# A change to a kernel

A Trainium2 kernel in raw Bass. Each change is traced through the code before it is run; then its result is given, and at the end why.

## The inputs

From the reference program:

~~~python
kernel_name = 'mk_gnn_resnorm_d1_gnn_r8_930787'
_drawn_inputs = setup_inputs
def setup_inputs(seed: int=0):
    np.random.seed(seed)
    _w = jnp.asarray
    def _rec_inputs():
        import jax
        import jax.numpy as jnp
        _gk = jax.random.key(seed)
        x = -0.0003713 + 1 * jax.random.normal(jax.random.fold_in(_gk, 1), (6250, 128), jnp.float32)
        _s = jax.random.randint(jax.random.fold_in(_gk, 2), (100000,), 0, 6250, jnp.int32)
        _d = jax.random.randint(jax.random.fold_in(_gk, 3), (100000,), 0, 6250, jnp.int32)
        _loop = jnp.arange(6250, dtype=jnp.int32)
        src = jnp.concatenate([_s, _d, _loop])
        dst = jnp.concatenate([_d, _s, _loop])
        _o = jnp.argsort(dst, stable=True)
        src = src[_o]
        dst = dst[_o]
        edge_attr_128 = 0.000189758 + 1.00013 * jax.random.normal(jax.random.fold_in(_gk, 11), (206250, 128), jnp.float32)
        return (x, src, dst, edge_attr_128)
    x, src, dst, edge_attr_128 = _rec_inputs()
    def _L0_gnn_setup():
        import jax, jax.numpy as jnp
        import numpy as np
        EPS = 1e-05
        key = jax.random.key(seed)
        ks = jax.random.split(key, 10)
        N, E, D = (12500, 50000, 128)
        H = 2 * D
        x = jax.random.normal(ks[0], (N, D), dtype=jnp.float32)
        edge_index = jax.random.randint(ks[1], (2, E), 0, N, dtype=jnp.int64)
        edge_attr = jax.random.normal(ks[2], (E, D), dtype=jnp.float32)
        s = 1.0 / np.sqrt(D)
        W1 = jax.random.uniform(ks[3], (D, H), jnp.float32, -s, s)
        b1 = jnp.zeros((H,), jnp.float32)
        W2 = jax.random.uniform(ks[4], (H, D), jnp.float32, -1.0 / np.sqrt(H), 1.0 / np.sqrt(H))
        b2 = jnp.zeros((D,), jnp.float32)
        ln_w = jnp.ones((D,), jnp.float32)
        ln_b = jnp.zeros((D,), jnp.float32)
        gn_w = jnp.ones((D,), jnp.float32)
        gn_b = jnp.zeros((D,), jnp.float32)
        gn_ms = jnp.ones((D,), jnp.float32)
        return {'x': x, 'edge_index': edge_index, 'edge_attr': edge_attr, 'W1': W1, 'b1': b1, 'W2': W2, 'b2': b2, 'ln_w': ln_w, 'ln_b': ln_b, 'gn_w': gn_w, 'gn_b': gn_b, 'gn_ms': gn_ms}
    _L0_gnn_all = _L0_gnn_setup()
    _L0_gnn_in = {k: v for k, v in _L0_gnn_all.items() if k in ('W1', 'b1', 'W2', 'b2', 'ln_w', 'ln_b', 'gn_w', 'gn_b', 'gn_ms')}
    del _L0_gnn_all
    return {'x': x, 'src': src, 'dst': dst, 'edge_attr_128': edge_attr_128, 'L0_gnn_W1': _L0_gnn_in['W1'], 'L0_gnn_b1': _L0_gnn_in['b1'], 'L0_gnn_W2': _L0_gnn_in['W2'], 'L0_gnn_b2': _L0_gnn_in['b2'], 'L0_gnn_ln_w': _L0_gnn_in['ln_w'], 'L0_gnn_ln_b': _L0_gnn_in['ln_b'], 'L0_gnn_gn_w': _L0_gnn_in['gn_w'], 'L0_gnn_gn_b': _L0_gnn_in['gn_b'], 'L0_gnn_gn_ms': _L0_gnn_in['gn_ms']}
def setup_inputs(seed=0):
    import zlib
    import numpy as np
    out = dict(_drawn_inputs(seed))
    spreads = {'L0_gnn_b1': (0.0, 0.8),
     'L0_gnn_b2': (0.0, 0.8),
     'L0_gnn_ln_w': (1.0, 0.6),
     'L0_gnn_ln_b': (0.0, 0.8),
     'L0_gnn_gn_w': (1.0, 0.2),
     'L0_gnn_gn_b': (0.0, 0.1),
     'L0_gnn_gn_ms': (1.0, 0.2)}
    factors = {}
    for name, (base, spread) in spreads.items():
        noise = np.random.default_rng([zlib.crc32(name.encode()), seed]).standard_normal(out[name].shape)
        drawn = base * np.exp(spread * noise) if base else spread * noise
        out[name] = jnp.asarray(drawn.astype(out[name].dtype))
    for name, factor in factors.items():
        out[name] = (out[name] * factor).astype(out[name].dtype)
    return out
~~~

## The kernel

This version passes the check below. Parts that the changes do not touch are left out, as marked.

~~~python
from contextlib import ExitStack
import concourse.bass as bass
from concourse import mybir
ALU = mybir.AluOpType
ACT = mybir.ActivationFunctionType
F32 = mybir.dt.float32
F32R = mybir.dt.float32r
BF16 = mybir.dt.bfloat16
I32 = mybir.dt.int32
I16 = mybir.dt.int16
AX_X = mybir.AxisListType.X
P = 128
EPS = 1e-5
TILES = 16
GROUP = P * TILES
WINDOW = 80
HALF = TILES // 2
HALVES = 6
PLACES = 3
GPC = 3
HPC = 2 * GPC
PAD = 1.0e6
PAIR = 2
STRIDE = 16
CHUNK = 250
PAIRS = CHUNK // PAIR
BATCH = 25
BATCHES = PAIRS // BATCH
BP = BATCH + 1
MARKED = 3
BANK = 5
BANKS = PAIRS // BANK
BPB = BATCH // BANK
# ... lines 34 to 39 stand in the diff
BLOCK = 4
def gnn_kernel(nc, x, src, dst, edge_attr, W1, b1, W2, b2, ln_w, ln_b, gn_w, gn_b, gn_ms, out):
    N, D = x.shape
    E = src.shape[0]
    H = W1.shape[1]
    HC = H // P
    FULL = E // GROUP
    REST = E - FULL * GROUP
    REST_P, REST_E = REST // TILES, REST % TILES
    GROUPS = FULL + 1
    CHUNKS = N // CHUNK
    LEAD = (FULL // GPC) - CHUNKS
    LEAD0 = 2
    assert D == P and REST and REST_E > HALF and GROUPS <= P and FULL == (LEAD + CHUNKS) * GPC + 1
    assert CHUNKS * CHUNK == N and CHUNKS % 2 == 1 and LEAD > LEAD0 + 3
    PASSES = -(-N // WINDOW)
    NT = -(-N // P)
    LAST = N - (NT - 1) * P
    BLOCKS = (NT - 1) // BLOCK
# ... lines 59 to 74 stand in the diff
        def psum(name, shape, dt=F32):
            return ctx.enter_context(nc.psum_tensor(name, shape, dt))
        def sem(name):
            return ctx.enter_context(nc.semaphore(name))
        edges = sb("edges", [P, HALVES, HALF * D])
        onehot = sb("onehot", [P, PLACES, HALF * WINDOW])
        counts = sb("counts", [P, NT, CHUNK], F32R)
        x_hi = sb("x_hi", [P, NT, D], F32R)
        x_lo = sb("x_lo", [P, NT, D], F32R)
        LW = P * BP
        KW = KEYS * BP
        pool_m = sb("pool_m", [P, max(2 * NT * D, MARKED * (LW + KW))], BF16)
        mark_lo = [pool_m[:, s * (LW + KW):s * (LW + KW) + LW].rearrange("p (v n) -> p v n", n=BP)
                   for s in range(MARKED)]
        mark_key = [pool_m[:, s * (LW + KW) + LW:(s + 1) * (LW + KW)].rearrange("p (v n) -> p v n", n=BP)
                    for s in range(MARKED)]
# ... lines 91 to 98 stand in the diff
        stats = behind_f[:, 9 * NT:9 * NT + 6 * CHUNKS].rearrange("p (c s) -> p c s", s=6)
        values = sb("values", [P, P, BP], BF16)
        pair_row = values[:, :, :].rearrange("p v n -> p (v n)")[:, 0:NPAIR + 7].bitcast(I16)
        agg = sb("agg", [P, N + WINDOW])
# ... lines 103 to 109 stand in the diff
        gelu = behind_f[:, 12 * NT + 1:12 * NT + 1 + 2 * BLOCK * P].rearrange("p (u n) -> p u n", u=2)
        w1 = sb("w1", [P, H])
        w2 = sb("w2", [P, HC, D])
        b1c = sb("b1c", [P, HC])
        par = sb("par", [P, 6])
        B2, LNW, LNB, GNW, GNB, GNM = range(6)
        iota_f = sb("iota_f", [P, P])
        prow_i = sb("prow_i", [P, 1], I32)
# ... lines 118 to 136 stand in the diff
        turned_lo = sb("turned_lo", [P, BATCHES, BP], BF16)
        turned_key = sb("turned_key", [P, BATCHES, BP], BF16)
        ident = sb("ident", [P, P])
# ... lines 140 to 142 left out
        hi = sb("hi", [P, 1])
        base_f = lo_f
        base_i = sb("base_i", [1, P], I32)
# ... lines 146 to 152 stand in the diff
        pass_base = sb("pass_base", [P, 1])
        mv = sb("mv", [P, 2])
        st = sb("st", [P, 24])
        banks = [psum(f"bank{i}", [P, 512]) for i in range(8)]
        cps = banks[0:RING]
        eps = [b[0:WINDOW, 0:D] for b in banks[3:6]]
        turned_sum = [b[:, D:D + WINDOW] for b in banks[3:6]]
        turn_ps, sps = banks[6], banks[7]
        KEY0, LO0 = 0, P
# ... lines 162 to 173 stand in the diff
        x_high = sem("x_high")
        consts_ready = sem("consts_ready")
        setup = sem("setup")
# ... lines 177 to 191 left out
        tile_staged = sem("tile_staged")
        row_staged = sem("row_staged")
        gathers_begun = sem("gathers_begun")
        begins_loaded = sem("begins_loaded")
        near_loaded = sem("near_loaded")
        prep = sem("prep")
# ... lines 198 to 243 left out
        edge_full = edge_attr[0:FULL * GROUP, :].rearrange("(g p j) d -> g p (j d)", p=P, j=TILES)
        rest0 = FULL * GROUP
        edge_rest = edge_attr[rest0:rest0 + REST_P * TILES, :].rearrange("(p j) d -> p (j d)", j=TILES)
# ... lines 247 to 253 stand in the diff
            for k in range(2):
                more = min(HALF, REST_E - k * HALF) * D
                eng.dma_start(edges[0:REST_P, u0 + k, :], edge_rest[:, k * HD:(k + 1) * HD]).then_inc(loaded, 16)
# ... lines 257 to 260 left out
        def _(sp):
            sp.wait_ge(rows_padded, 2)
            sp.dma_start(rows_i[0:FULL, :], dst_full).then_inc(dst_loaded, 16)
            sp.dma_start(rows_i[FULL:GROUPS, 0:REST], dst_rest).then_inc(dst_loaded, 16)
# ... lines 265 to 267 left out
            with sp.Fori(0, LEAD + CHUNKS) as r:
                for u in range(HPC):
                    load(r * GPC + u // 2, u % 2, u, r * HPC + (u + 1))
            for k in range(2):
                load(FULL - 1, k, k, 2 * (FULL - 1) + k + 1)
            sp.wait_ge(halves_free, 2 * FULL + 2)
# ... lines 274 to 277 left out
            def load_group(g, n):
# ... lines 279 to 281 left out
                for to, a in ((edge_dst, dst), (edge_src, src)):
                    v = a[0:FULL * GROUP].rearrange("(g p j) -> g p j", p=P, j=TILES)
# ... lines 284 to 287 left out
            with sp.If(sp.value_load(flag_i[0:1, 0:1], min_val=0, max_val=1) > 0):
                with sp.Fori(0, PASSES) as w:
                    with sp.Fori(0, FULL) as g:
                        load_group(g, w * GROUPS + g)
                    general(w * GROUPS + FULL)
                    load_rest(sp, 0, group_loaded)
                    for to, a in ((edge_dst, dst), (edge_src, src)):
                        whole = a[rest0:rest0 + REST_P * TILES].rearrange("(p j) -> p j", j=TILES)
                        more = a[rest0 + REST_P * TILES:E].rearrange("(a j) -> a j", a=1)
                        sp.dma_start(to[0:REST_P, :], whole).then_inc(group_loaded, 16)
                        sp.dma_start(to[REST_P:REST_P + 1, 0:REST_E], more).then_inc(group_loaded, 16)
            sp.wait_ge(agg_ready, 1)
            sp.dma_start(xs[:, 0:NT - 1, :], x[0:(NT - 1) * P, :].rearrange("(t p) d -> p t d", p=P)
                         ).then_inc(xs_loaded, 16)
            sp.dma_start(xs[0:LAST, NT - 1, :], x[(NT - 1) * P:N, :]).then_inc(xs_loaded, 16)
            out_blocks = out[0:BLOCKS * BLOCK * P, :].rearrange("(k t p) d -> k p t d", p=P, t=BLOCK)
            with sp.Fori(0, BLOCKS) as k:
                sp.wait_ge(out_ready, BLOCK * (k + 1))
                sp.dma_start(out_blocks[k, :, :, :], xs[:, bass.ds(k * BLOCK, BLOCK), :]).then_inc(out_stored, 16)
            sp.wait_ge(out_ready, NT)
            sp.dma_start(out[(NT - 1) * P:N, :], xs[0:LAST, NT - 1, :]).then_inc(out_stored, 16)
            sp.wait_ge(out_stored, 16 * (BLOCKS + 1))
        @block.gpsimd
        def _(pool):
            pool.iota(iota_i[:, :], [[1, P]], base=0, channel_multiplier=0)
# ... lines 313 to 315 left out
            pool.iota(pair_i[:, :], [[PAIR * PAIRS, CHUNKS + 1]], base=0, channel_multiplier=PAIR)
            pool.memset(ones_b[:, :], 1.0)
            pool.memset(ones[:, :], 1.0).then_inc(consts_ready, 1)
            for s, places in ((halves_free, HALVES), (sums_copied, 3), (sums_turned, 3), (edges_added, 3),
                              (banks_done, CREDIT), (chunk_summed, 1), (chunk_added, 1)):
# ... lines 321 to 343 stand in the diff
                    pool.wait_ge(group_loaded, (n + 1) * 128)
                    pool.sem_inc(gathers_begun, 1)
                    for j in range(TILES):
                        pool.indirect_dma_start(edges[:, 2 + j // HALF, (j % HALF) * D:(j % HALF + 1) * D], None, x,
                                                bass.IndirectOffsetOnAxis(edge_src[:, j:j + 1], 0)
# ... lines 349 to 376 stand in the diff
            act.dma_start(w2[:, :, :], W2.rearrange("(c p) d -> p c d", p=P)).then_inc(weights_loaded, 16)
            for c in range(HC):
# ... lines 379 to 385 left out
            def three_copies(r):
                for j in range(GPC):
                    copy_sums(r * GPC + j, j)
            def copy_keys(c):
                act.wait_ge(marks_ready, c * BATCHES)
                act.wait_ge(keys_turned, c + 1)
                for at, to in ((LO0, turned_lo), (KEY0, turned_key)):
                    nc.scalar.copy(to[:, :, 0:BATCH], turn_ps[:, at:at + PAIRS].rearrange("p (b n) -> p b n", n=BATCH)
# ... lines 394 to 406 stand in the diff
                    act.wait_ge(banks_done, c * BANKS + (k + 1 + CREDIT))
                    nodes = BANK * PAIR
                    nc.scalar.copy(counts[:, :, k * nodes:(k + 1) * nodes].rearrange("p q n -> p n q"),
                                   cps[k % RING][:, 0:nodes * NT].rearrange("p (n q) -> p n q", q=NT)
                                   ).then_inc(banks_free, 1)
                    if k in (9, 17, 24):
                        j = (9, 17, 24).index(k)
                        copy_sums(c * GPC + (LEAD * GPC + j), j)
                    if k == KEYS_AT:
                        copy_keys(c + 1)
            with act.Fori(0, CHUNKS) as c:
                copy_chunk(c)
            copy_sums(FULL - 1, 0)
            copy_sums(FULL, 1)
            act.wait_ge(mode_ready, 1)
            with act.If(act.value_load(flag_i[0:1, 0:1], min_val=0, max_val=1) > 0):
                with act.Fori(0, PASSES * GROUPS) as n:
# ... lines 424 to 431 left out
            with act.Fori(0, CHUNKS // 2) as it:
                for u in range(2):
                    relu(u, it * 2 + (u + 1))
            relu(0, CHUNKS)
            for k, a in enumerate((st[:, 4:5], st[:, 9:10])):
# ... lines 437 to 439 left out
            def activate(k, u, free, width):
                if free is not None:
                    act.wait_ge(out_turned, free)
                nc.scalar.activation(gelu[:, u, 0:width], h[:, bass.ds(k * (BLOCK * P), width)],
# ... lines 444 to 447 left out
            with act.Fori(1, BLOCKS // 2) as it:
# ... lines 449 to 454 left out
        def _(pe):
            def search(steps):
                for i in steps:
                    pe.wait_ge(below_ready, i + 1)
                    for c in range(i % 2 * SEARCH, min(CHUNKS, (i % 2 + 1) * SEARCH)):
                        at = (c - i % 2 * SEARCH) * PAIRS
                        last = nc.tensor.matmul(turn_ps[0:PAIRS, c:c + 1], below[:, i % 2, at:at + PAIRS],
# ... lines 462 to 464 left out
            search(range(0, DST_AT + 2))
            pe.wait_ge(consts_ready, 2)
            pe.wait_ge(diag_ready, 1)
            for k in range(2):
                last = nc.tensor.matmul(sps[:, k * P:(k + 1) * P], ones[:, :], diag[:, k, :],
# ... lines 470 to 472 left out
            rows = rows_f.rearrange("g (p j) -> g p j", j=TILES)
            for j in range(TILES):
                last = nc.tensor.transpose(banks[j // 4][:, (j % 4) * P:(j % 4 + 1) * P], rows[:, :, j], ident[:, :])
                if j % 4 == 3:
                    last.then_inc(turned, 1)
            search(range(DST_AT + 2, 2 * SETS))
            def sum_tiles(u, s, k, first, tiles):
                oh = onehot[:, u % PLACES, :].rearrange("p (j w) -> p j w", w=WINDOW)
# ... lines 481 to 495 left out
            def three_groups(r, first=False):
                for j in range(GPC):
                    for k in range(2):
                        u = 2 * j + k
                        begin_half(r * GPC + j, k, edge_loaded[u], r * 16 + 16)
                        sum_tiles(u, j, k, None, range(HALF))
                    if not (first and j == 0):
# ... lines 503 to 509 stand in the diff
                for at, rows in ((LO0, lo_f), (KEY0, node_f)):
# ... lines 511 to 516 stand in the diff
                    b = k // BPB
                    if k % BPB == 0:
                        pe.wait_ge(marks_ready, c * BATCHES + (b + 1))
# ... lines 520 to 527 left out
                    if k < BANKS - 1:
                        t = k * tiles
                        u = t // HALF
                        g = c * GPC + (LEAD * GPC + u // 2)
                        if t % HALF == 0:
                            begin_half(g, u % 2, edge_loaded[u], (c + LEAD) * 16 + 16)
# ... lines 534 to 541 left out
                for q in range(NT):
                    for part in (x_hi, x_lo):
                        last = nc.tensor.matmul(sps[:, 0:CHUNK], part[:, q, :], counts[:, q, :],
                                                start=(q == 0 and part is x_hi), stop=(q == NT - 1 and part is x_lo))
                last.then_inc(chunk_summed, 1)
            pe.wait_ge(x_split, NT // PIECE)
            with pe.Fori(0, CHUNKS) as c:
                count_chunk(c)
            for g, loaded, count in ((FULL - 1, edge_loaded, (LEAD + CHUNKS) * 16 + 16), (FULL, None, 64)):
                for k in range(2):
                    u = 2 * (g - FULL + 1) + k
                    begin_half(g, k, loaded[u] if loaded else tail_loaded, count)
                    sum_tiles(u, g - FULL + 1, k, None, range(HALF))
                turn_sums(g - 1, (g - 1) % 3)
            turn_sums(FULL, 1)
# ... lines 557 to 559 left out
            with pe.If(pe.value_load(flag_i[0:1, 0:1], min_val=0, max_val=1) > 0):
                with pe.Fori(0, PASSES * GROUPS) as n:
                    pe.wait_ge(group_marked, n + 1)
                    pe.wait_ge(group_gathered, (n + 1) * (16 * TILES))
                    for i in range(4):
                        oh = onehot[:, i % 2, :].rearrange("p (j w) -> p j w", w=WINDOW)
# ... lines 566 to 574 left out
            def up(c, u, free):
                if free is not None:
                    pe.wait_ge(hidden_ready, free)
                for k in range(HC):
                    last = nc.tensor.matmul(zps[u][:, k, 0:CHUNK], w1[:, k * P:(k + 1) * P],
                                            agg[:, bass.ds(c * CHUNK, CHUNK)], start=True, stop=True,
# ... lines 581 to 595 left out
            with pe.Fori(0, (CHUNKS - 3) // 2) as it:
# ... lines 597 to 599 left out
            down(0, CHUNKS * HC, CHUNKS - 2)
            for k in range(2):
                pe.wait_ge(mean_in, k + 1)
                nc.tensor.matmul(turn_ps[:, k:k + 1], ones[:, :], st[:, k:k + 1],
# ... lines 604 to 614 left out
            with pe.Fori(1, BLOCKS // 2) as it:
# ... lines 616 to 621 left out
        def _(dve):
            steps = [0]
            def link(ins, chain, count):
                count[0] += 1
                ins.then_inc(chain, 1)
# ... lines 627 to 636 stand in the diff
            link(dve.memset(hi[:, :], 0.0), setup, steps)
            dve.wait_ge(consts_ready, 1)
# ... lines 639 to 644 stand in the diff
            link(dve.tensor_scalar(tile_end[:, :], tile_end_i[:, :], 1.0 / PAIR, None, ALU.mult), setup, steps)
            def search(i):
                if i >= 2:
                    dve.wait_ge(below_used, i - 1)
                v = range(i % 2 * SEARCH * PAIRS, min(NPAIR, (i % 2 + 1) * SEARCH * PAIRS))
                dve.tensor_scalar(below[:, i % 2, 0:len(v)], pair_row[:, v[0]:v[-1] + 1],
                                  tile_end[:, i // 2:i // 2 + 1], None, ALU.is_gt).then_inc(below_ready, 1)
            for i in range(0, DST_AT):
                search(i)
            link(dve.memset(rows_f[96:P, :], 0.0), setup, steps)
# ... lines 655 to 660 stand in the diff
            link(dve.tensor_tensor(rows_f[0:GROUPS, REST:GROUP], rows_f[0:GROUPS, REST:GROUP],
                                   pad_f[0:GROUPS, :], ALU.add), setup, steps)
            dve.engine_nop().then_inc(rows_ready, 1)
            search(DST_AT + 1)
            link(dve.tensor_reduce(lo[0:GROUPS, :], rows_f[0:GROUPS, :], AX_X, ALU.min), setup, steps)
            assert steps[0] == ROWS_READ
            link(dve.tensor_tensor(hi[:, :], hi[:, :], lo[:, :], ALU.subtract), setup, steps)
            dve.tensor_scalar(diag[:, 0, :], ident[:, :], lo[:, 0:1], None, ALU.mult)
            dve.tensor_scalar(diag[:, 1, :], ident[:, :], hi[:, 0:1], None, ALU.mult).then_inc(diag_ready, 1)
            search(DST_AT + 2)
            search(DST_AT + 3)
# ... lines 672 to 674 left out
            link(dve.tensor_reduce(wide[:, 0:1], sps[:, P:2 * P], AX_X, ALU.max), setup, steps)
            for q in range(TILES // 4):
                dve.wait_ge(turned, q + 1)
                dve.tensor_tensor(dst_cols[:, q * 4:q * 4 + 4, :],
                                  banks[q][:, :].rearrange("p (j g) -> p j g", g=P)[:, :, 0:GROUPS],
                                  base_f[:, 0:GROUPS].rearrange("p (a g) -> p a g", a=1).to_broadcast([P, 4, GROUPS]),
                                  ALU.subtract).then_inc(setup, 1)
            steps[0] += TILES // 4
            dve.wait_ge(setup, steps[0])
            window = iota_f[:, 0:WINDOW].rearrange("p (a w) -> p a w", a=1).to_broadcast([P, HALF, WINDOW])
            def mark(g, k, j):
                dve.wait_ge(halves_free, g * 2 + (k + HALVES + 1 - PLACES))
                oh = onehot[:, (2 * j + k) % PLACES, :].rearrange("p (j w) -> p j w", w=WINDOW)
                dve.tensor_tensor(oh, window, dst_cols[:, k * HALF:(k + 1) * HALF, bass.ds(g, 1)
                                                       ].to_broadcast([P, HALF, WINDOW]),
                                  ALU.is_equal).then_inc(onehot_ready, 1)
            def base_of(g):
                return dve.value_load(base_i[0:1, bass.ds(g, 1)], min_val=0, max_val=N - 1)
            def add(g, s, base, chunks=None):
# ... lines 694 to 697 left out
                at = agg[:, bass.ds(base, WINDOW)]
                dve.tensor_tensor(at, at, turned_sum[s], ALU.add).then_inc(edges_added, 1)
            def three_groups(r, first=False):
                for j in range(GPC):
                    mark(r * GPC + j, 0, j)
                    if not first:
                        add(r * GPC + (j - GPC), j, base_of(r * GPC + (j - GPC)))
                    mark(r * GPC + j, 1, j)
            def split_x(i):
                at = bass.ds(i * PIECE, PIECE)
                dve.tensor_tensor(x_lo[:, at, :], xs[:, at, :], x_hi[:, at, :].bitcast(F32), ALU.subtract
# ... lines 709 to 723 stand in the diff
            split_x(0)
# ... lines 725 to 756 stand in the diff
                if b == 0:
                    dve.wait_ge(keys_ready, c * 2 + 2)
                if b < BATCHES - MARKED:
# ... lines 760 to 762 left out
                for rows, to, n in ((turned_lo, mark_lo, P), (turned_key, mark_key, KEYS)):
                    last = dve.tensor_tensor(to[b % MARKED], values[:, 0:n, :],
                                             rows[:, b:b + 1, :].to_broadcast([P, n, BP]), ALU.is_equal)
                last.then_inc(marks_ready, 1)
            stage_tile(0)
            with dve.Fori(2, LEAD - 2) as r:
# ... lines 769 to 779 stand in the diff
                mark_batch(c, 0)
                mark(g, 0, 0)
                base = base_of(g - GPC)
                mark_batch(c, 1)
                add(g - GPC, 0, base, chunks)
# ... lines 785 to 787 left out
            def rest(c, before, groups):
                g = c * GPC + LEAD * GPC
# ... lines 790 to 793 left out
                add(g + (1 - GPC), 1, base, c + 1)
# ... lines 795 to 798 left out
                add(g + (2 - GPC), 2, base)
                mark(g + 2, 0, 2)
                make_keys(c + 1)
                mark(g + 2, 1, 2)
            def add_chunk(c, groups):
                dve.wait_ge(chunk_summed, c + 2)
                dve.wait_ge(edges_added, groups + 3)
                at = agg[:, bass.ds(c * CHUNK, CHUNK)]
                dve.tensor_tensor(at, at, sps[:, 0:CHUNK], ALU.add).then_inc(chunk_added, 1)
            head(0, None)
            rest(0, None, None)
            with dve.Fori(1, CHUNKS) as c:
                head(c, c)
                rest(c, c - 1, c * GPC + (LEAD * GPC - 2))
            for g in (FULL - 1, FULL):
                mark(g, 0, g % GPC)
                add(g - 3, (g - 3) % 3, base_of(g - 3), CHUNKS)
                mark(g, 1, g % GPC)
            add_chunk(CHUNKS - 1, FULL - 2)
            dve.wait_ge(chunk_added, CHUNKS + 1)
            for g in range(FULL - 2, GROUPS):
                add(g, g % 3, base_of(g))
            dve.wait_ge(edges_added, GROUPS + 3)
            steps = [0]
            def step(ins):
                link(ins, norm, steps)
            step(dve.memset(st[:, 20:21], 0.0))
            step(dve.tensor_reduce(st[0:PAIRS, 20:21], covered[0:PAIRS, :], AX_X, ALU.add))
            dve.engine_nop().then_inc(cover_in, 1)
            dve.wait_ge(cover_summed, 1)
            step(dve.tensor_scalar(wide[:, 1:2], sps[:, 0:1], float(E), None, ALU.not_equal))
            step(dve.tensor_scalar(wide[:, 0:1], wide[:, 0:1], float(WINDOW), None, ALU.is_ge))
# ... lines 831 to 833 left out
            with dve.If(dve.value_load(flag_i[0:1, 0:1], min_val=0, max_val=1) > 0):
                dve.memset(agg[:, :], 0.0).then_inc(agg_clear, 1)
                dve.memset(pass_base[:, :], -float(WINDOW)).then_inc(agg_clear, 1)
                dve.wait_ge(agg_clear, 2)
                with dve.Fori(0, PASSES) as w:
                    dve.tensor_scalar(pass_base[:, :], pass_base[:, :], float(WINDOW), None, ALU.add
# ... lines 840 to 842 left out
                    with dve.Fori(0, GROUPS) as g:
                        n = w * GROUPS + g
                        dve.memset(edge_dst[:, :], -1)
                        dve.memset(edge_src[:, :], 0).then_inc(slots_clear, 1)
                        dve.wait_ge(group_loaded, (n + 1) * 128)
                        dve.tensor_scalar(edge_dst_f[:, :], edge_dst[:, :], pass_base[:, 0:1], None, ALU.subtract
                                          ).then_inc(gchain, 1)
                        dve.wait_ge(gchain, n + 1)
                        for k in range(2):
                            oh = onehot[:, k, :].rearrange("p (j w) -> p j w", w=WINDOW)
                            near_k = edge_dst_f[:, k * HALF:(k + 1) * HALF].rearrange("p (j a) -> p j a", a=1)
                            last = dve.tensor_tensor(oh, window, near_k.to_broadcast([P, HALF, WINDOW]), ALU.is_equal)
                        last.then_inc(group_marked, 1)
                        dve.wait_ge(group_turned, n + 1)
                        at = agg[:, bass.ds(w * WINDOW, WINDOW)]
                        dve.tensor_tensor(at, at, turned_sum[0], ALU.add).then_inc(group_added, 1)
# ... lines 859 to 861 left out
            def keep(c, u, count):
                hc = h[:, bass.ds(c * CHUNK, CHUNK)]
                dve.wait_ge(h_summed, count)
                dve.tensor_scalar(hc, hps[u][:, 0:CHUNK], par[:, B2:B2 + 1], None, ALU.add).then_inc(h_ready, 1)
                dve.wait_ge(h_ready, count)
                dve.bn_stats(stats[:, bass.ds(c, 1), :].rearrange("p a s -> p (a s)"), hc).then_inc(h_stats, 1)
            with dve.Fori(0, CHUNKS // 2) as it:
                for u in range(2):
                    keep(it * 2 + u, u, it * 2 + (u + 1))
            keep(CHUNKS - 1, 0, CHUNKS)
            dve.wait_ge(h_stats, CHUNKS)
# ... lines 873 to 876 left out
            dve.tensor_scalar(c(0), m, 1.0 / D, None, ALU.mult).then_inc(mean_in, 1)
            dve.wait_ge(mean_summed, 1)
            step(dve.tensor_tensor(c(2), m, turn_ps[:, 0:1], ALU.subtract))
            step(dve.tensor_tensor(c(3), c(2), c(2), ALU.mult))
            step(dve.tensor_tensor(c(3), c(3), v, ALU.add))
            dve.tensor_scalar(c(1), c(3), 1.0 / D, None, ALU.mult).then_inc(mean_in, 1)
            dve.wait_ge(mean_summed, 2)
            dve.tensor_scalar(c(4), turn_ps[:, 1:2], EPS, None, ALU.add).then_inc(root_in, 1)
            dve.wait_ge(root_out, 1)
            step(dve.reciprocal(c(4), c(4)))
            step(dve.tensor_tensor(c(5), c(4), par[:, LNW:LNW + 1], ALU.mult))
            step(dve.tensor_scalar(c(6), c(2), c(5), par[:, LNB:LNB + 1], ALU.mult, ALU.add))
            step(dve.tensor_tensor(c(7), c(6), par[:, GNM:GNM + 1], ALU.mult))
            step(dve.tensor_tensor(c(7), c(6), c(7), ALU.subtract))
            step(dve.tensor_tensor(c(8), c(7), c(7), ALU.mult))
            step(dve.tensor_tensor(c(9), c(5), c(5), ALU.mult))
            step(dve.scalar_tensor_tensor(c(9), v, c(9), c(8), ALU.mult, ALU.add))
            dve.tensor_scalar(c(9), c(9), EPS, None, ALU.add).then_inc(root_in, 1)
            dve.wait_ge(root_out, 2)
            step(dve.reciprocal(c(9), c(9)))
            step(dve.tensor_tensor(c(9), c(9), par[:, GNW:GNW + 1], ALU.mult))
            step(dve.tensor_tensor(c(10), c(5), c(9), ALU.mult))
            step(dve.tensor_scalar(c(11), c(7), c(9), par[:, GNB:GNB + 1], ALU.mult, ALU.add))
            step(dve.tensor_tensor(c(12), c(10), m, ALU.mult))
            step(dve.tensor_tensor(c(12), c(11), c(12), ALU.subtract))
            dve.engine_nop().then_inc(affine_ready, 1)
            dve.wait_ge(xs_loaded, 32)
            def finish(t0, u, count, tiles, rows):
                y = xs[0:rows, bass.ds(t0, tiles), :]
                dve.wait_ge(out_turned, count)
                got = ops[u][0:rows, 0:tiles * P].rearrange("p (t d) -> p t d", d=P)
                dve.scalar_tensor_tensor(y, y, 2.0, got, ALU.mult, ALU.add).then_inc(y_ready, 1)
                dve.wait_ge(y_ready, count)
                for t in range(tiles):
                    dve.bn_stats(lnstats[0:rows, bass.ds(t0 + t, 1), :].rearrange("p a s -> p (a s)"),
                                 xs[0:rows, bass.ds(t0 + t, 1), :].rearrange("p a d -> p (a d)")
                                 ).then_inc(ln_stats, 1)
            dve.memset(lnstats[:, NT - 1, :], 1.0).then_inc(ln, 1)
            dve.wait_ge(ln, 1)
            with dve.Fori(0, BLOCKS // 2) as it:
                for u in range(2):
                    finish(it * (2 * BLOCK) + u * BLOCK, u, it * 2 + (u + 1), BLOCK, P)
            finish(NT - 1, 0, BLOCKS + 1, 1, LAST)
            dve.wait_ge(ln_stats, NT)
            steps = [1]
            def lnstep(ins):
                link(ins, ln, steps)
            even, odd = lnstats[:, :, 1], lnstats[:, :, 4]
            dve.tensor_tensor(lngap[:, :], even, odd, ALU.subtract)
            lnstep(dve.tensor_tensor(lnmean[:, :], even, odd, ALU.add))
            dve.tensor_scalar(lnmean[:, :], lnmean[:, :], 0.5, None, ALU.mult)
            dve.tensor_tensor(rstd[:, :], lnstats[:, :, 2], lnstats[:, :, 5], ALU.add)
            lnstep(dve.tensor_tensor(lngap[:, :], lngap[:, :], lngap[:, :], ALU.mult))
            dve.tensor_scalar(lngap[:, :], lngap[:, :], 0.25, EPS, ALU.mult, ALU.add)
            lnstep(dve.tensor_scalar(rstd[:, :], rstd[:, :], 1.0 / D, None, ALU.mult))
            dve.tensor_tensor(rstd[:, :], rstd[:, :], lngap[:, :], ALU.add).then_inc(root_in, 1)
            dve.wait_ge(root_out, 3)
            lnstep(dve.reciprocal(rstd[:, :], rstd[:, :]))
            def normalise(t, rows):
                yt = xs[0:rows, bass.ds(t, 1), :].rearrange("p a d -> p (a d)")
                dve.tensor_scalar(yt, yt, lnmean[0:rows, bass.ds(t, 1)], rstd[0:rows, bass.ds(t, 1)],
                                  ALU.subtract, ALU.mult).then_inc(out_ready, 1)
            with dve.Fori(0, BLOCKS) as k:
                for t in range(BLOCK):
                    normalise(k * BLOCK + t, P)
            normalise(NT - 1, LAST)
_INS = ['x', 'src', 'dst', 'edge_attr_128', 'L0_gnn_W1', 'L0_gnn_b1', 'L0_gnn_W2', 'L0_gnn_b2', 'L0_gnn_ln_w',
        'L0_gnn_ln_b', 'L0_gnn_gn_w', 'L0_gnn_gn_b', 'L0_gnn_gn_ms']
_OUTS = [((6250, 128), 'float32')]
def kernel(**inputs):
# ... lines 947 to 952 left out
    for name in _INS:
        a = _np.ascontiguousarray(inputs[name])
        arrays[f"in_{name}_dram"] = a
        args.append(nc.dram_tensor(f"in_{name}_dram", a.shape, _mybir.dt.from_np(a.dtype), kind="ExternalInput").ap())
    for i, (shape, dtype) in enumerate(_OUTS):
# ... lines 958 to 963 left out
~~~

## The check

Each version is built for the chip and then run in the instruction-level simulator with its race detector on. The run must end, and the outputs must be finite and agree with the reference within bounds. A version can fail by a data race, a semaphore race, a deadlock, NaN or inf, wrong values, a read of memory that it has not written, or a refusal by the build. The simulator fills memory that was never written with NaN and refuses most reads of bytes that still belong to an earlier tile. The race detector takes semaphore waits and drains, with what follows from them, as order. Queue order serves between TensorE's matmuls and transposes, except in the row-tile case below; on another engine it does not order a compute instruction's write after an earlier compute instruction's read, whatever the distance. It also counts as data races, when nothing orders them, two engines on one PSUM bank and 32-partition quadrant, reads included; two matmuls from different row tiles of one tiling mode into one bank and quadrant; and two Pool instructions in which different Q7 cores both read or both write the same 16 partitions, the cores being counted from each operand's start partition. A wait on an engine's compute instruction covers its earlier compute instructions. Most reads of SBUF or PSUM bytes last written under another tensor's name are refused, padding included.

## Change 1, to the kernel above

~~~diff
--- before.py
+++ after.py
@@ -34,6 +34,8 @@
 CREDIT = BPB + 1
 RING = 3
 SHIFT = 7
+DST_SHIFT = 13
+NO_EDGE = (1 << 30) - 1
 KEYS_AT = 20
 SEARCH = 13
 PIECE = 7
@@ -59,16 +61,15 @@
     assert PIECE * (LEAD - 1) == NT
     assert BLOCKS * BLOCK == NT - 1 and BLOCKS % 2 == 0
     KEYS = PAIR * NT
-    ET = E // P
+    SPAN = 2 * P
+    ET = E // SPAN
     SETS = -(-ET // P)
     NPAIR = N // PAIR
-    ROWS = ET * (P // STRIDE) + 1
-    SAFE = (E - P) // STRIDE // 16 * 16
-    LATE = ROWS - SAFE
-    LATE_E = E - SAFE * STRIDE
-    LATE_W = (LATE - 1) * STRIDE + P
-    rows_dst = nc.dram_tensor("rows_dst", (ROWS, P), I32, kind="Internal").ap()
-    rows_src = nc.dram_tensor("rows_src", (ROWS, P), I32, kind="Internal").ap()
+    ROWS = (ET * SPAN + P) // STRIDE + 1
+    LISTED = (ROWS - 1) * STRIDE + P
+    assert N <= 1 << DST_SHIFT and 0 < LISTED - E <= P and STRIDE == 1 << 4
+    listed = nc.dram_tensor("listed", (LISTED,), I32, kind="Internal").ap()
+    listed_rows = nc.dram_tensor("listed_rows", (ROWS, P), I32, kind="Internal").ap()
     with ExitStack() as ctx:
         def sb(name, shape, dt=F32):
             return ctx.enter_context(nc.sbuf_tensor(name, shape, dt))
@@ -91,8 +92,7 @@
         x_raw = pool_m[:, 0:2 * NT * D].bitcast(F32)
         xs = x_raw.rearrange("p (t d) -> p t d", d=D)
         behind = pool_m[:, 2 * NT * D:MARKED * (LW + KW)]
-        late = behind[0:1, 0:4 * LATE_W].bitcast(I32).rearrange("p (k e) -> p k e", k=2)
-        below = behind[:, 4 * LATE_W:4 * LATE_W + 2 * SEARCH * PAIRS].rearrange("p (s v) -> p s v", s=2)
+        below = behind[:, 0:2 * SEARCH * PAIRS].rearrange("p (s v) -> p s v", s=2)
         behind_f = behind.bitcast(F32)
         lnstats = behind_f[:, 0:6 * NT].rearrange("p (t s) -> p t s", s=6)
         lnmean, lngap, rstd = [behind_f[:, k * NT:(k + 1) * NT] for k in (6, 7, 8)]
@@ -103,7 +103,8 @@
         h = agg[:, 0:N]
         rows_f = agg[:, 0:GROUP]
         rows_i = agg[:, GROUP:2 * GROUP].bitcast(I32)
-        pad_f = agg[:, 2 * GROUP:3 * GROUP - REST]
+        src_rows = agg[:, 2 * GROUP:3 * GROUP].bitcast(I32)
+        pad_f = onehot[:, :, :].rearrange("p s e -> p (s e)")[:, 0:GROUP - REST]
         dst_cols = sb("dst_cols", [P, TILES, GROUPS], BF16)
         hidden = onehot[:, :, :].rearrange("p s e -> p (s e)")[:, 0:2 * HC * CHUNK].rearrange(
             "p (u k n) -> p u k n", u=2, k=HC)
@@ -118,19 +119,23 @@
         prow_f = sb("prow_f", [P, 1])
         pair_i = sb("pair_i", [P, CHUNKS + 1], I32)
         pair_f = sb("pair_f", [P, CHUNKS + 1])
+        pair_w = sb("pair_w", [P, CHUNKS + 1])
         tile_end_i = sb("tile_end_i", [P, SETS], I32)
         tile_end = sb("tile_end", [P, SETS])
         tile_f = sb("tile_f", [P, CHUNKS + 1])
-        tile_slot = sb("tile_slot", [P, 1], I32)
+        tile_rows = sb("tile_rows", [P, CHUNKS + 1, 2], I32)
+        tile_slot = sb("tile_slot", [P, 2], I32)
         row_slot = sb("row_slot", [P, 1], I32)
         first_i = sb("first_i", [P, 1], I32)
         first_f = sb("first_f", [P, 1])
-        begins = sb("begins", [P, P], I32)
-        iota_i = begins
-        junk = sb("junk", [P, P])
-        near = sb("near", [P, 2, P], I32)
+        begins = sb("begins", [P, SPAN], I32)
+        near = begins[:, 0:P]
+        iota_i = begins[:, 0:P]
+        junk = sb("junk", [P, SPAN])
+        no_edges = sb("no_edges", [1, P], I32)
         lo_i = sb("lo_i", [P, P], I32)
         hi_i = sb("hi_i", [P, P], I32)
+        node_i = sb("node_i", [P, P], I32)
         lo_f = sb("lo_f", [P, P])
         node_f = sb("node_f", [P, P])
         covered = sb("covered", [P, CHUNKS + 1])
@@ -146,7 +151,7 @@
         wide = sb("wide", [P, 2])
         flag_i = sb("flag_i", [1, 1], I32)
         sums = sb("sums", [WINDOW, D])
-        diag = near[:, :, :].bitcast(F32)
+        diag = junk[:, :].rearrange("p (k n) -> p k n", k=2)
         edge_dst = sb("edge_dst", [P, TILES], I32)
         edge_src = sb("edge_src", [P, TILES], I32)
         edge_dst_f = sb("edge_dst_f", [P, TILES])
@@ -162,12 +167,14 @@
         zps = [banks[u][:, :].rearrange("p (k n) -> p k n", k=HC) for u in range(2)]
         hps = [banks[2], banks[3]]
         ops = [banks[4], sps]
-        DST_AT = 8
+        DST_AT = 4
         ROWS_READ = 11
         rows_padded = sem("rows_padded")
         dst_loaded = sem("dst_loaded")
         ends_loaded = sem("ends_loaded")
-        late_loaded = sem("late_loaded")
+        src_loaded = sem("src_loaded")
+        listed_ready = sem("listed_ready")
+        listed_stored = sem("listed_stored")
         table_built = sem("table_built")
         x_loaded = sem("x_loaded")
         x_split = sem("x_split")
@@ -247,7 +254,7 @@
         edge_last = edge_attr[rest0 + REST_P * TILES:E, :].rearrange("(a j) d -> a (j d)", a=1)
         dst_full = dst[0:FULL * GROUP].rearrange("(g e) -> g e", e=GROUP)
         dst_rest = dst[FULL * GROUP:E].rearrange("(a e) -> a e", a=1)
-        dst_tiles = dst[0:ET * P].rearrange("(t e) -> t e", e=P)
+        dst_tiles = dst[0:ET * SPAN].rearrange("(t e) -> t e", e=SPAN)
         def column(a):
             return a.rearrange("(p a) -> p a", a=1)
         def load_rest(eng, u0, loaded):
@@ -321,23 +328,24 @@
                 pool.sem_inc(s, places)
             pool.wait_ge(setup, ROWS_READ)
             pool.wait_ge(turned, TILES // 4)
+            pool.wait_ge(listed_stored, 48)
             pool.memset(agg[:, :], 0.0).then_inc(agg_zeroed, 1)
             pool.wait_ge(below_ready, 2 * SETS)
             pool.iota(values[:, :, :], [[1, P], [0, BP]], base=0, channel_multiplier=0,
                       allow_small_or_imprecise_dtypes=True).then_inc(pads_ready, 1)
-            def offset(slot):
-                return bass.IndirectOffsetOnAxis(slot[0:PAIRS, 0:1], 0)
             with pool.Fori(0, CHUNKS + 1) as c:
+                pool.wait_ge(table_built, 16)
                 pool.wait_ge(tile_staged, c + 1)
                 pool.sem_inc(gathers_begun, 1)
-                pool.indirect_dma_start(begins[0:PAIRS, :], None, dst_tiles, offset(tile_slot)
-                                        ).then_inc(begins_loaded, 16)
-                pool.wait_ge(table_built, 64)
+                for k in range(2):
+                    pool.indirect_dma_start(begins[0:PAIRS, k * P:(k + 1) * P], None, listed_rows,
+                                            bass.IndirectOffsetOnAxis(tile_slot[0:PAIRS, k:k + 1], 0)
+                                            ).then_inc(begins_loaded, 16)
                 pool.wait_ge(row_staged, c + 1)
                 pool.sem_inc(gathers_begun, 1)
-                for k, rows in enumerate((rows_src, rows_dst)):
-                    pool.indirect_dma_start(near[0:PAIRS, k, :], None, rows, offset(row_slot)
-                                            ).then_inc(near_loaded, 16)
+                pool.indirect_dma_start(near[0:PAIRS, :], None, listed_rows,
+                                        bass.IndirectOffsetOnAxis(row_slot[0:PAIRS, 0:1], 0)
+                                        ).then_inc(near_loaded, 16)
             pool.wait_ge(mode_ready, 1)
             with pool.If(pool.value_load(flag_i[0:1, 0:1], min_val=0, max_val=1) > 0):
                 with pool.Fori(0, PASSES * GROUPS) as n:
@@ -349,28 +357,31 @@
                                                 ).then_inc(group_gathered, 16)
         @block.scalar
         def _(act):
-            act.wait_ge(rows_padded, 1)
+            act.wait_ge(rows_padded, 2)
             whole = (SETS - 1) * P
             with nc.allow_non_contiguous_dma("a word of each tile"):
                 act.dma_start(tile_end_i[:, 0:SETS - 1],
-                              dst_tiles[0:whole, P - 1].rearrange("(s p) -> p s", p=P)).then_inc(ends_loaded, 16)
+                              dst_tiles[0:whole, SPAN - 1].rearrange("(s p) -> p s", p=P)).then_inc(ends_loaded, 16)
                 act.dma_start(tile_end_i[0:ET - whole, SETS - 1:SETS],
-                              dst_tiles[whole:ET, P - 1:P]).then_inc(ends_loaded, 16)
+                              dst_tiles[whole:ET, SPAN - 1:SPAN]).then_inc(ends_loaded, 16)
+            act.dma_start(src_rows[0:FULL, :], src[0:FULL * GROUP].rearrange("(g e) -> g e", e=GROUP)
+                          ).then_inc(src_loaded, 16)
+            act.dma_start(src_rows[FULL:GROUPS, 0:REST], src[FULL * GROUP:E].rearrange("(a e) -> a e", a=1)
+                          ).then_inc(src_loaded, 16)
             act.wait_ge(rows_padded, 3)
             act.dma_start(x_raw[:, 0:(NT - 1) * D].rearrange("p (t d) -> p t d", d=D),
                           x[0:(NT - 1) * P, :].rearrange("(t p) d -> p t d", p=P)).then_inc(x_loaded, 16)
             act.dma_start(x_raw[0:LAST, (NT - 1) * D:NT * D], x[(NT - 1) * P:N, :]).then_inc(x_loaded, 16)
-            for k, a in enumerate((src, dst)):
-                act.dma_start(late[0:1, k, 0:LATE_E], a[SAFE * STRIDE:E].rearrange("(a e) -> a e", a=1)
-                              ).then_inc(late_loaded, 16)
-            act.wait_ge(late_loaded, 32)
-            for k, (a, rows) in enumerate(((src, rows_src), (dst, rows_dst))):
-                act.dma_start(rows[0:SAFE, :], bass.AP(a.tensor, 0, [[STRIDE, SAFE], [1, P]])
-                              ).then_inc(table_built, 16)
-                v = late[0:1, k, :]
-                act.dma_start(rows[SAFE:ROWS, :].rearrange("(a r) e -> a r e", a=1),
-                              bass.AP(v.tensor, v.offset, [v.ap[0], [STRIDE, LATE], [1, P]])
-                              ).then_inc(table_built, 16)
+            act.dma_start(listed[E:LISTED].rearrange("(a e) -> a e", a=1), no_edges[:, 0:LISTED - E]
+                          ).then_inc(listed_stored, 16)
+            act.wait_ge(listed_ready, 1)
+            act.dma_start(listed[0:FULL * GROUP].rearrange("(g e) -> g e", e=GROUP), src_rows[0:FULL, :]
+                          ).then_inc(listed_stored, 16)
+            act.dma_start(listed[FULL * GROUP:E].rearrange("(a e) -> a e", a=1), src_rows[FULL:GROUPS, 0:REST]
+                          ).then_inc(listed_stored, 16)
+            act.wait_ge(listed_stored, 48)
+            act.dma_start(listed_rows, bass.AP(listed.tensor, 0, [[STRIDE, ROWS], [1, P]])
+                          ).then_inc(table_built, 16)
             for k, a in enumerate((b2, ln_w, ln_b, gn_w, gn_b, gn_ms)):
                 act.dma_start(par[:, k:k + 1], column(a)).then_inc(params_loaded, 16)
             act.dma_start(w1[:, :], W1).then_inc(weights_loaded, 16)
@@ -394,13 +405,14 @@
                                    ).then_inc(keys_ready, 1)
             for r in range(LEAD0):
                 three_copies(r)
-            with act.Fori(LEAD0, LEAD) as r:
+            with act.Fori(LEAD0, LEAD - 1) as r:
                 three_copies(r)
             act.wait_ge(pads_ready, 2)
             act.wait_ge(keys_turned, 1)
             for at, to in ((LO0, turned_lo), (KEY0, turned_key)):
                 nc.scalar.copy(to[:, :, 0:BATCH], turn_ps[:, at:at + PAIRS].rearrange("p (b n) -> p b n", n=BATCH)
                                ).then_inc(keys_ready, 1)
+            three_copies(LEAD - 1)
             def copy_chunk(c):
                 act.wait_ge(chunk_summed, c + 1)
                 for k in range(BANKS):
@@ -503,7 +515,7 @@
                         turn_sums(r * GPC + (j - 1), (j - 1) % 3)
             for r in range(LEAD0):
                 three_groups(r, r == 0)
-            with pe.Fori(LEAD0, LEAD) as r:
+            with pe.Fori(LEAD0, LEAD - 1) as r:
                 three_groups(r)
             def turn_keys(c):
                 pe.wait_ge(keys_made, c + 1)
@@ -511,6 +523,7 @@
                     last = nc.tensor.transpose(turn_ps[:, at:at + PAIRS], rows[0:PAIRS, :], ident[0:PAIRS, 0:PAIRS])
                 last.then_inc(keys_turned, 1)
             turn_keys(0)
+            three_groups(LEAD - 1)
             def count_chunk(c):
                 tiles = HPC * HALF // (BANKS - 1)
                 for k in range(BANKS):
@@ -627,10 +640,10 @@
                 dve.wait_ge(chain, count[0])
             link(dve.memset(tile_end_i[:, :], 2 * N), setup, steps)
             dve.engine_nop().then_inc(rows_padded, 1)
+            dve.memset(src_rows[96:P, :], 0)
             link(dve.memset(rows_i[96:P, :], -1), setup, steps)
             dve.engine_nop().then_inc(rows_padded, 1)
-            dve.memset(late[:, 0, :], 0)
-            dve.memset(late[:, 1, :], -1)
+            dve.memset(no_edges[:, :], NO_EDGE)
             link(dve.memset(x_raw[96:P, (NT - 1) * D:NT * D], 0.0), setup, steps)
             dve.engine_nop().then_inc(rows_padded, 1)
             dve.memset(lo[:, :], 0.0)
@@ -639,6 +652,7 @@
             dve.tensor_copy(iota_f[:, :], iota_i[:, :])
             dve.tensor_copy(pair_f[:, :], pair_i[:, :])
             link(dve.tensor_copy(prow_f[:, :], prow_i[:, :]), setup, steps)
+            dve.tensor_scalar(pair_w[:, :], pair_f[:, :], float(1 << DST_SHIFT), None, ALU.mult)
             dve.tensor_scalar(ident[:, :], iota_f[:, :], prow_f[:, 0:1], None, ALU.is_equal
                               ).then_inc(consts_ready, 1)
             dve.wait_ge(ends_loaded, 32)
@@ -655,6 +669,9 @@
             dve.wait_ge(dst_loaded, 32)
             link(dve.tensor_copy(rows_f[0:GROUPS, :], rows_i[0:GROUPS, :]), setup, steps)
             search(DST_AT)
+            dve.wait_ge(src_loaded, 32)
+            dve.scalar_tensor_tensor(src_rows[0:GROUPS, :], rows_i[0:GROUPS, :], DST_SHIFT, src_rows[0:GROUPS, :],
+                                     ALU.logical_shift_left, ALU.bitwise_or).then_inc(listed_ready, 1)
             dve.tensor_reduce(hi[0:GROUPS, :], rows_f[0:GROUPS, :], AX_X, ALU.max)
             link(dve.tensor_scalar(pad_f[0:GROUPS, :], rows_f[0:GROUPS, REST:GROUP], 0.0, PAD,
                                    ALU.is_lt, ALU.mult), setup, steps)
@@ -709,15 +726,17 @@
                                   ).then_inc(x_split, 1)
             for i in range(DST_AT + 4, 2 * SETS):
                 search(i)
-                if i == DST_AT + 6:
+                if i == DST_AT + 5:
                     dve.memset(tile_f[:, :], 0.0)
                     dve.memset(turned_lo[:, :, :], -1.0)
                     link(dve.memset(turned_key[:, :, :], -1.0), setup, steps)
                     dve.engine_nop().then_inc(pads_ready, 1)
             three_groups(0, True)
             dve.wait_ge(below_used, 2 * SETS)
-            link(dve.tensor_scalar(tile_f[0:PAIRS, 0:CHUNKS], turn_ps[0:PAIRS, 0:CHUNKS], float(ET - 1), None,
-                                   ALU.min), setup, steps)
+            link(dve.tensor_copy(tile_f[0:PAIRS, 0:CHUNKS], turn_ps[0:PAIRS, 0:CHUNKS]), setup, steps)
+            for k in range(2):
+                link(dve.tensor_scalar(tile_rows[:, :, k], tile_f[:, :], float(SPAN // STRIDE),
+                                       float(k * P // STRIDE), ALU.mult, ALU.add), setup, steps)
             dve.wait_ge(agg_zeroed, 1)
             three_groups(1)
             dve.wait_ge(x_high, 1)
@@ -725,32 +744,35 @@
             def prep_chain(ins, count):
                 ins.then_inc(prep, 1)
                 dve.wait_ge(prep, count)
-            STEPS = 8
+            STEPS = 9
             def stage_tile(c):
-                dve.tensor_copy(tile_slot[0:PAIRS, :], tile_f[0:PAIRS, bass.ds(c, 1)]).then_inc(tile_staged, 1)
+                dve.tensor_copy(tile_slot[0:PAIRS, :], tile_rows[0:PAIRS, bass.ds(c, 1), :].rearrange(
+                    "p a k -> p (a k)")).then_inc(tile_staged, 1)
             def stage_row(c):
-                dve.wait_ge(begins_loaded, c * 16 + 16)
+                dve.wait_ge(begins_loaded, c * 32 + 32)
                 n = c * STEPS
-                prep_chain(dve.tensor_scalar(junk[0:PAIRS, :], begins[0:PAIRS, :], pair_f[0:PAIRS, bass.ds(c, 1)], 0.0,
+                prep_chain(dve.tensor_scalar(junk[0:PAIRS, :], begins[0:PAIRS, :], pair_w[0:PAIRS, bass.ds(c, 1)], 0.0,
                                              ALU.is_lt, ALU.add, accum_out=first_f[0:PAIRS, :]), n + 1)
-                prep_chain(dve.scalar_tensor_tensor(first_i[0:PAIRS, :], tile_f[0:PAIRS, bass.ds(c, 1)], float(P),
+                prep_chain(dve.scalar_tensor_tensor(first_i[0:PAIRS, :], tile_f[0:PAIRS, bass.ds(c, 1)], float(SPAN),
                                                     first_f[0:PAIRS, :], ALU.mult, ALU.add), n + 2)
                 dve.tensor_scalar(row_slot[0:PAIRS, :], first_i[0:PAIRS, :], 4, None, ALU.arith_shift_right
                                   ).then_inc(row_staged, 1)
             def make_keys(c):
-                dve.wait_ge(near_loaded, c * 32 + 32)
+                dve.wait_ge(near_loaded, c * 16 + 16)
                 n = c * STEPS + 2
-                s, d = near[0:PAIRS, 0, :], near[0:PAIRS, 1, :]
-                dve.tensor_scalar(node_f[0:PAIRS, :], d, pair_f[0:PAIRS, bass.ds(c, 1)], None, ALU.subtract
-                                  ).then_inc(prep, 1)
-                dve.tensor_scalar(lo_i[0:PAIRS, :], s, P - 1, None, ALU.bitwise_and).then_inc(prep, 1)
-                prep_chain(dve.tensor_scalar(hi_i[0:PAIRS, :], s, SHIFT, None, ALU.arith_shift_right), n + 3)
-                dve.scalar_tensor_tensor(junk[0:PAIRS, :], node_f[0:PAIRS, :], -1.0, node_f[0:PAIRS, :],
+                w = near[0:PAIRS, :]
+                dve.tensor_scalar(lo_i[0:PAIRS, :], w, P - 1, None, ALU.bitwise_and).then_inc(prep, 1)
+                dve.tensor_scalar(hi_i[0:PAIRS, :], w, SHIFT, (1 << DST_SHIFT - SHIFT) - 1, ALU.arith_shift_right,
+                                  ALU.bitwise_and).then_inc(prep, 1)
+                prep_chain(dve.tensor_scalar(node_i[0:PAIRS, :], w, DST_SHIFT, None, ALU.arith_shift_right), n + 3)
+                prep_chain(dve.tensor_scalar(node_f[0:PAIRS, :], node_i[0:PAIRS, :], pair_f[0:PAIRS, bass.ds(c, 1)], None,
+                                             ALU.subtract), n + 4)
+                dve.scalar_tensor_tensor(junk[0:PAIRS, 0:P], node_f[0:PAIRS, :], -1.0, node_f[0:PAIRS, :],
                                          ALU.add, ALU.mult).then_inc(prep, 1)
                 dve.tensor_copy(lo_f[0:PAIRS, :], lo_i[0:PAIRS, :]).then_inc(prep, 1)
                 prep_chain(dve.scalar_tensor_tensor(node_f[0:PAIRS, :], node_f[0:PAIRS, :], float(NT), hi_i[0:PAIRS, :],
-                                                    ALU.mult, ALU.add), n + 6)
-                dve.tensor_scalar(junk[0:PAIRS, :], junk[0:PAIRS, :], 0.0, 0.0, ALU.is_equal, ALU.add,
+                                                    ALU.mult, ALU.add), n + 7)
+                dve.tensor_scalar(junk[0:PAIRS, 0:P], junk[0:PAIRS, 0:P], 0.0, 0.0, ALU.is_equal, ALU.add,
                                   accum_out=covered[0:PAIRS, bass.ds(c, 1)]).then_inc(keys_made, 1)
                 dve.wait_ge(keys_made, c + 1)
             def mark_batch(c, b):
@@ -769,11 +791,12 @@
                 three_groups(r)
                 split_x(r - 1)
             stage_row(0)
-            for r in range(LEAD - 2, LEAD):
-                three_groups(r)
-                split_x(r - 1)
+            three_groups(LEAD - 2)
+            split_x(LEAD - 3)
+            make_keys(0)
             dve.wait_ge(pads_ready, 2)
-            make_keys(0)
+            three_groups(LEAD - 1)
+            split_x(LEAD - 2)
             def head(c, chunks):
                 g = c * GPC + LEAD * GPC
                 stage_tile(c + 1)
~~~

### Trace

1. The hunks in order.
- Constants: `DST_SHIFT = 13` and `NO_EDGE` are added.
- Sizes: tiles grow to `SPAN` = 256. `listed` and `listed_rows` replace the two row tables.
- `late` goes, and `below` moves to the start of `behind`.
- `src_rows` takes agg[4096:6144], and `pad_f` moves to `onehot`.
- SBUF gains `pair_w`, `tile_rows`, `no_edges` and `node_i`. `tile_slot`, `begins` and `junk` widen. `near` aliases `begins`, and `diag` aliases `junk`.
- `DST_AT` is 4. `late_loaded` goes; `src_loaded`, `listed_ready` and `listed_stored` arrive.
- Pool waits for the table first, then makes two gathers into `begins` and one into `near`.
- ScalarE loads src, stores `listed` and builds the table.
- ScalarE and TensorE handle keys 0 before round LEAD-1.
- VectorE packs the words, `STEPS` is 9, and `make_keys(0)` precedes the last round.

2. Sizes. N=6250 and E=206250 give FULL=100, REST=1450, GROUPS=101, CHUNKS=25, LEAD=8, NT=49. ET=805, SETS=7, ROWS=206208/16+1=12889, LISTED=206336. LISTED-E=86 satisfies the assert. Tile 805 uses rows 12880 and 12888, and the last row is 12888, so both are in bounds.

3. Packed comparison. A word is dst*8192+src, compared in fp32 with `pair_w`. Can rounding flip it? The largest word of the previous node lies 8192-6249=1943 below the threshold, against a rounding step of 4. Thresholds are exact. `NO_EDGE` decodes to node 131071, whose key near 6.1 million matches no value below 98. If memset rounds it to 2^30, the node is 131072, equally harmless.

4. `scalar_tensor_tensor(... DST_SHIFT ... logical_shift_left, bitwise_or)` works on int32. The Trainium skill states that in bit-vector mode an immediate is a raw pattern and shifts are exact. How the builder encodes the 13 is not printed. Rows 100, columns 1450 on, hold -1 and 0, both written by the memsets, so nothing unwritten is read.

5. Do the `listed` stores race with the clearing of agg? The two src_rows stores follow `listed_ready`. Pool's `wait_ge(listed_stored, 48)` covers them and the pad before `memset(agg)`. The table DMA also waits for 48, and its source ends at 12888*16+128=206336. One engine gets at most 12889+1 descriptors, below 65,535.

6. `begins` and `near` share bytes. `stage_row` reads `begins` and waits on `prep` before `row_staged`. `make_keys(c)` waits on `prep`, after all its reads of `near`, before `stage_tile(c + 1)`. Counts: begins_loaded 32 a trip, near_loaded 16. For `prep`, 2 in the row stage plus 7 (waits at n+3, n+4, n+7) gives 9 = STEPS. Those agree.

7. Search. There are 14 searches: VectorE runs 0 to 3, 4, 5, 6, 7, then 8 to 13, and i==9 clears `tile_f` and the pads. search(7) needs below_used 6, and TensorE has run 0 to 5 by then. The `setup` links up to the `lo` reduction number 11, equal to ROWS_READ.

8. Reordered rounds. TensorE runs rounds 2 to 6, then `turn_keys(0)`. VectorE reaches `make_keys(0)` after round 6's marks. mark(20,1) needs halves_free 45, which is 39 consumed, and those come without keys. ScalarE copies round 6, then the keys, then round 7. No cycle appears.

9. Moved wait. Formerly `make_keys(0)` followed `split_x(6)`, and its `prep` waits covered that read. Now `split_x(LEAD - 2)` is followed by `stage_tile(1)`, `mark_batch(0, 0)`, `mark(24, 0, 0)` and `mark_batch(0, 1)`. `split_x(6)` reads pool_m bf16 columns 10752 to 12544. `mark_key[1]` spans 9204 to 11752, so 1000 columns are rewritten. keys_ready 2 comes from `make_keys(0)`, before the split. halves_free 52 means 46 halves, up to group 22, also before it. The waits on lines 760 to 762 are left out. VectorE queue order does not order a write after a read for the detector. No printed wait closes this, though a drain inside `value_load` cannot be excluded.

10. Space: the total is large, so it is added up in bytes per partition.
- edges 24576, onehot 7680, counts 49000, x_hi and x_lo 50176: 131432.
- pool_m 3*5876*2=35256: 166688. values 6656: 173344. agg 25320: 198664. dst_cols 3232: 201896.
- w1, w2 2048, b1c 8, par 24: 203976. iota_f 512, prow 8, the three pair tensors 312, tile_end pair 56, tile_f 104, tile_rows 208: 205176.
- slots and firsts 20: 205196. begins 1024, junk 1024, no_edges 512: 207756.
- lo_i, hi_i, node_i 1536, lo_f, node_f 1024: 210316. covered 104, turned pair 520, ident 512: 211452.
- hi 4, base_i 512, wide 8, flag_i 4, sums 512, edge_* 192, pass_base 4, mv 8, st 96: 212792.

11. The left-out lines 140 to 142 must hold `ones`, `ones_b` and `lo`. `ones[:, :]` is the stationary operand of a matmul whose fp32 result fills `sps`, and the result is used on all partitions, so it is [P, P]. In fp32, matching `diag`, that is 512 bytes, giving at least 213304 before `ones_b` and `lo`.

12. Limit. The Trainium skill's SBUF page gives 224 KiB less 16 KiB of descriptor scratch, about 208 KiB, which is 212992 bytes. The new total exceeds it by at least 312. The earlier version lacks pair_w 104, tile_rows 208, tile_slot's 4, 512 each in begins and junk, no_edges 512 and node_i 512, and has near 1024 and 48 more in tile_end: 1292 less, about 212012, which fits. `no_edges` costs its 512 bytes on every partition although it has one row.

13. Weighing. The space overrun is met at build on every schedule and comes first. It rests on the exact limit and on the size of `ones`. Behind it stands the unordered overwrite of the `split_x(6)` source by `mark_batch(0, 1)`. The arithmetic, bounds and semaphores otherwise hold. The forecast is a refusal by the build for lack of SBUF space, with a data race as the next candidate.

Verdict before the run: the build refuses it (chance of passing: 27 in 100).

### Result

The version was refused by the build.

~~~text
AssertionError: ran out of SBUF while allocating tensor base_i (dt.int32[1, 128]); need 512B, have 348B (base=228996, top=229344)
  line 983, in kernel: gnn_kernel(nc, *args)
  line 150, in gnn_kernel: base_i = sb("base_i", [1, P], I32)
  line 75, in sb: return ctx.enter_context(nc.sbuf_tensor(name, shape, dt))
~~~

## Trying a fix

Steps 10 to 12 found this: `base_i` needs 512 bytes and has 348, and later tensors need at least 824 more. `no_edges`, `node_i` and `lo_i` can share idle bytes. The patch also orders step 9's `split_x(6)` read before the overwrite.

~~~diff
--- before.py
+++ after.py
@@ -133,8 +133,8 @@
         iota_i = begins[:, 0:P]
         junk = sb("junk", [P, SPAN])
-        no_edges = sb("no_edges", [1, P], I32)
-        lo_i = sb("lo_i", [P, P], I32)
+        no_edges = behind[0:1, 2 * SEARCH * PAIRS:2 * SEARCH * PAIRS + 2 * P].bitcast(I32)
+        lo_i = junk[:, P:SPAN].bitcast(I32)
         hi_i = sb("hi_i", [P, P], I32)
-        node_i = sb("node_i", [P, P], I32)
+        node_i = begins[:, P:SPAN]
         lo_f = sb("lo_f", [P, P])
         node_f = sb("node_f", [P, P])
@@ -798,4 +798,5 @@
             three_groups(LEAD - 1)
             split_x(LEAD - 2)
+            dve.wait_ge(x_split, NT // PIECE)
             def head(c, chunks):
                 g = c * GPC + LEAD * GPC
~~~

The views free 1536 bytes against a shortage of 988, or about 1120 with 32-byte starts. `behind` is idle past `below` until `mark_batch(0, 2)`, after the pad store. The upper halves of `begins` and `junk` are idle inside `make_keys`. The added wait counts 7 splits, all issued before it. Left-out uses of `lo_i` and the integer shift immediate remain the main risks; a pass is likely. Chance of passing: 80 in 100.

The patched version passed the check.

The run confirms that the three views free enough SBUF and pass the check, so the patch cures the shortage; the patched version was not run on a chip. Without padding, 1536 bytes freed leave 548 to spare. The forecast's "about 1120 with 32-byte starts" is not shown by the message. The figures 512 and 348 come from the message; steps 10 to 12 found only that the total overruns the space. No run tested the `x_split` wait alone. It keeps VectorE from overlapping `split_x(6)` with `stage_tile(1)`. The packed words stay.

## Why change 1 failed

The rule that decides is the allocator's: every tensor takes its bytes per partition, a one-row tensor in full, and all of them together must end at or below the top. The message gives that top, 229344; the 224 KiB active per partition on the Trainium skill's SBUF page are 229376 bytes, 32 more. Before the change the tensors took 1292 bytes less and ended below the top.

On a chip. The build refuses this version, so no program exists and nothing reaches a chip.

The trace in hindsight. The forecast was right. Steps 10 to 12 decided it. The printed sum of 212792 recounts correctly, and so do the 1292 bytes added.

Step 12's "about 212012" for the earlier version is too low: it counts `ones` alone of the left-out tensors. By the count below it is at most 213948 - 1292 = 212656, which still fits.

Step 11 inferred `ones` from left-out lines and gave only a lower bound. If the base includes 16384 bytes of scratch and there is no padding between tensors, the message puts 212612 before `base_i`, against 211456 printed. The left-out tensors then take at most 1156 bytes, and the full total is at most 213948. The message settles the top and the room left at `base_i`; the share of the scratch in the base is an assumption.

Step 9's second fault is untested, and its lines 760 to 762 were left out. The patched version waits for all seven splits before `stage_tile(1)`, so it does not have that gap.

To carry over. When a change to a kernel with nearly full SBUF adds or widens tensors, add up every tensor in bytes per partition, charging one-row tensors in full and leaving room for padding between tensors, and compare with the space left after the descriptor scratch, about 208 KiB. Where left-out declarations remain, bound them from their uses.
